# A change to a kernel

A Trainium2 kernel in raw Bass. Each change is traced through the code before it is run; then its result is given, and at the end why.

## The inputs

From the reference program:

~~~python
kernel_name = 'mk_recurrent_d2_jaxref_r8_ce2b8d'
~~~

The reference program's inputs, by name, type and shape:

~~~text
L0_attn_x: float32 [4, 1024, 256]
L0_attn_Wq: float32 [256, 256]
L0_attn_bq: float32 [256]
L0_attn_Bq: float32 [16, 256]
L0_attn_Aq: float32 [256, 16]
L0_attn_Wk: float32 [256, 256]
L0_attn_bk: float32 [256]
L0_attn_Bk: float32 [16, 256]
L0_attn_Ak: float32 [256, 16]
L0_attn_Wv: float32 [256, 256]
L0_attn_bv: float32 [256]
L0_attn_Bv: float32 [16, 256]
L0_attn_Av: float32 [256, 16]
L0_attn_Wo: float32 [256, 256]
L0_attn_bo: float32 [256]
L0_attn_Bo: float32 [16, 256]
L0_attn_Ao: float32 [256, 16]
L0_ffn_gate_w: float32 [32, 256]
L0_ffn_gate_bias: float32 [32]
L0_ffn_fc1_w: float32 [128, 256]
L0_ffn_fc2_w: float32 [256, 128]
L0_ffn_w1: float32 [32, 128, 128]
L0_ffn_w2: float32 [32, 128, 128]
L0_ffn_shared_up_w: float32 [512, 256]
L0_ffn_shared_down_w: float32 [256, 512]
L1_attn_Wq: float32 [2048, 256]
L1_attn_Wk: float32 [2048, 256]
L1_attn_Wv: float32 [2048, 256]
L1_attn_Wo: float32 [256, 2048]
L1_attn_bo: float32 [256]
L1_ffn_w1: float32 [704, 256]
L1_ffn_w2: float32 [704, 256]
L1_ffn_w3: float32 [256, 704]
~~~

## The kernel

This version passes the check below. Parts that the changes do not touch are left out, as marked.

~~~python
from contextlib import ExitStack
import numpy as np
import concourse.bass as bass
from concourse import mybir
F32 = mybir.dt.float32
FR = mybir.dt.float32r
BF16 = mybir.dt.bfloat16
ALU = mybir.AluOpType
ACT = mybir.ActivationFunctionType
AX = mybir.AxisListType
B, L, D = 4, 1024, 256
NTOK = B * L
CH = 512
NCH = NTOK // CH
E = 32
H0, D0 = 16, 16
H1, D1 = 32, 64
FF = 704
EPS = 1e-5
class Chain:
    def __init__(self, sem):
        self.sem, self.n, self.ops = sem, 0, []
    def __call__(self, fn, *waits, inc=True):
        self.ops.append((fn, waits, self.sem if inc else None, 1))
        self.n += inc
        return (self.sem, self.n)
    def dma(self, slot, out, in_, *waits):
        slot.n += 16
        self.ops.append((lambda e: e.dma_start(out, in_), waits, slot.sem, 16))
        return (slot.sem, slot.n)
    def wait(self, *waits):
        self.ops.append((None, waits, None, 0))
    def play(self, eng):
        met = {}
        def need(w):
            if w is None:
                return
            if isinstance(w, list):
                for x in w:
                    need(x)
                return
            sem, value = w
            if met.get(id(sem), 0) < value:
                eng.wait_ge(sem, value)
                met[id(sem)] = value
# ... lines 46 to 53 left out
    def __init__(self, sem):
        self.sem, self.n = sem, 0
class Buf:
    def __init__(self, ap, slot=None):
        self.ap, self.slot, self.free, self.ready = ap, slot, [], []
class Ring:
    def __init__(self, bufs):
        self.bufs, self.at = bufs, 0
    def take(self):
        b = self.bufs[self.at % len(self.bufs)]
        self.at += 1
        return b
class Phase:
    def __init__(self, nc, name):
        self.nc, self.name, self.ctx = nc, name, ExitStack()
        self.count = 0
    def __enter__(self):
        self.ctx.__enter__()
        self.T, self.V, self.S, self.G, self.Q = (
            Chain(self.sem(f"q{x}")) for x in ("pe", "ve", "ac", "po", "sp"))
        return self
    def sem(self, name):
        return self.ctx.enter_context(self.nc.semaphore(f"{self.name}_{name}"))
    def slot(self):
        self.count += 1
        return Slot(self.sem(f"d{self.count}"))
    def sb(self, name, shape, dt=F32):
        return self.ctx.enter_context(self.nc.sbuf_tensor(f"{self.name}_{name}", shape, dt))
    def ring(self, name, n, shape, dt=F32, dma=False):
        return Ring([Buf(self.sb(f"{name}{i}", shape, dt), self.slot() if dma else None) for i in range(n)])
    def play(self):
        with self.nc.Block() as block:
            for on, chain in ((block.sync, self.Q), (block.gpsimd, self.G), (block.scalar, self.S),
                              (block.tensor, self.T), (block.vector, self.V)):
                on(chain.play)
    def __exit__(self, *a):
        return self.ctx.__exit__(*a)
def mm(out, lhsT, rhs, start, stop):
    return lambda e: e.matmul(out, lhsT, rhs, start=start, stop=stop)
def act(out, in_, func, **kw):
    return lambda e: e.activation(out, in_, func, **kw)
def tt(out, a, b, op):
    return lambda e: e.tensor_tensor(out, a, b, op)
def ts(out, a, s1, s2, op0, op1=None):
    if op1 is None:
        return lambda e: e.tensor_scalar(out, a, s1, s2, op0)
    return lambda e: e.tensor_scalar(out, a, s1, s2, op0, op1)
def stt(out, a, s, b, op0, op1):
    return lambda e: e.scalar_tensor_tensor(out=out, in0=a, scalar=s, in1=b, op0=op0, op1=op1)
def copy(out, in_):
    return lambda e: e.tensor_copy(out, in_)
def spread(ap, axis, n):
    x = ap.unsqueeze(axis)
    shape = list(x.shape)
    shape[axis] = n
    return x.broadcast_to(shape)
def tr(out, in_, ident):
    return lambda e: e.transpose(out, in_, ident)
def mm3(T, out, lh, ll, rh, rl, first, last, *waits):
    T(mm(out, lh, rh, first, False), *waits, inc=False)
    T(mm(out, lh, rl, False, False), inc=False)
    return T(mm(out, ll, rh, False, last), inc=last)
def norm(P, M, xt, n, out, st, *waits):
    V, G = P.V, P.G
    stats, mv, var, rstd = st.ap
    now, half_ready = {}, M["half_ready"]
    def sums():
        ms = [V(lambda e, i=i: e.bn_stats(stats[:, i, :], xt[:, i, :]), *waits, st.free) for i in range(n)]
        ms = [V(lambda e, i=i: e.bn_aggr(mv[:, i, :], stats[:, i, :]), ms[i]) for i in range(n)]
        a = V(ts(var[:, 0:n], mv[:, 0:n, 1], EPS, None, ALU.add), ms)
        now["a"] = G(tt(rstd[:, 0:n], var[:, 0:n], M["half"][:, 0:n], ALU.pow), a, half_ready)
    def scale():
        st.free = [V(ts(out[:, i, :], xt[:, i, :], mv[:, i, 0:1], rstd[:, i:i + 1], ALU.subtract, ALU.mult),
                     now["a"]) for i in range(n)]
        return st.free
    return sums, scale
def first_half(nc, A, M, X):
    with Phase(nc, "f") as P:
        T, V, S, G, Q = P.T, P.V, P.S, P.G, P.Q
# ... lines 133 to 142 left out
        qfs = P.ring("qf", 2, [128, CH])
# ... lines 144 to 167 left out
        def load(c):
            b = xts.take()
            b.ready = [Q.dma(b.slot, b.ap[:, :, :], x_t[c], b.free)]
            return b
        def weights():
            def halves(n, part, src, *waits):
                h, l = M[f"{n}_h"][part], M[f"{n}_l"][part]
                a = S(act(h, src, ACT.Copy), *waits)
                return [a, V(tt(l, src, h.bitcast(F32), ALU.subtract), a)]
            al = slice(None)
# ... lines 178 to 199 left out
            def load_experts(k, *waits):
                m_1[k] = Q.dma(sl[k], r_1[k], A["w1T"][:, 8 * k:8 * k + 8, :], *waits)
# ... lines 202 to 207 left out
            def first():
                z = slice(E, 128)
                zs = [V(lambda e, n=n: e.memset(M[n][:, :, z].bitcast(F32), 0.0)) for n in ("wg_h", "wg_l")]
                got["wg"] = [zs, halves("wg", (al, al, slice(0, E)), r_f[:, :, 128:160], m_b)]
                got["wf"] = halves("wf", (al, al, al), r_f[:, :, 0:128], m_b)
                yTs.bufs[0].free = got["wg"][1] + got["wf"]
                got["bqk"] = [V(ts(M["bqk"][:, 0, :], bk[:, 0, :], 0.25, None, ALU.mult), m_b),
                              V(copy(M["bqk"][:, 1, :], bk[:, 1, :]), m_b)]
# ... lines 216 to 238 left out
            def shared_w():
                got["ws"] = halves("ws", (al, al, al), r_s, m_s)
                hss.bufs[0].free = got["ws"] + hss.bufs[0].free
            def experts(k):
                got[k] = halves("w1", (al, slice(8 * k, 8 * k + 8), al), r_1[k], m_1[k])
                b = hss.bufs[place[k][0]]
                b.free = b.free + got[k]
                if k == 1:
                    load_experts(3, got[1])
# ... lines 248 to 250 left out
        got = {}
# ... lines 252 to 254 left out
        def do_front(c):
# ... lines 256 to 268 left out
            xr = []
            def begin():
                f["ms"] = scale()
            def turn(k):
                pb = misc.take()
                for i in range(4):
                    m = T(tr(pb.ap[:, i * 128:(i + 1) * 128], xt.ap[:, i, k * 128:(k + 1) * 128], ident[:, :]),
                          f["ms"], got["w"], pb.free)
                xt.free = [m]
                a = S(act(xh.ap[:, k, :], pb.ap, ACT.Copy), m, xh.free)
                v = V(tt(xl.ap[:, k, :], pb.ap, xh.ap[:, k, :].bitcast(F32), ALU.subtract), a, xl.free)
                pb.free = [v]
                xr.extend([a, v])
            def gate():
                pb = misc.take()
                for k in range(2):
                    m = mm3(T, pb.ap, M["wg_h"][:, k, :], M["wg_l"][:, k, :], xh.ap[:, k, :], xl.ap[:, k, :],
                            k == 0, k == 1, list(xr), pb.free, got["wg"])
                sT = scT.take()
                a = S(act(sT.ap[:, :], pb.ap[0:E, :], ACT.Sigmoid), m, sT.free)
                pb.free = [a]
                f["sT"] = (sT, a)
            def gate_turn():
                sT, a = f["sT"]
                pb = misc.take()
                for i in range(4):
                    m = T(tr(pb.ap[:, i * E:(i + 1) * E], sT.ap[:, i * 128:(i + 1) * 128], ident[0:E, 0:E]),
                          a, pb.free)
                sT.free = [m]
                f["v"] = V(copy(sc.ap[:, :, :], pb.ap[:, 0:4 * E].rearrange("p (i e) -> p i e", e=E)), m, sc.free)
                pb.free = [f["v"]]
            def latent():
                pb = misc.take()
                for k in range(2):
                    m = mm3(T, pb.ap, M["wf_h"][:, k, :], M["wf_l"][:, k, :], xh.ap[:, k, :], xl.ap[:, k, :],
                            k == 0, k == 1, pb.free, got["wf"])
                a = S(act(lh.ap[:, :], pb.ap, ACT.Copy), m, lh.free)
                v2 = V(tt(ll.ap[:, :], pb.ap, lh.ap[:, :].bitcast(F32), ALU.subtract), a, ll.free)
                pb.free = [v2]
                f["lat"] = [a, v2]
            def qk(n, h):
                pb = misc.take()
                o = slice(n * 256 + h * 128, n * 256 + (h + 1) * 128)
                for k in range(2):
                    m = mm3(T, pb.ap, M["wqkv_h"][:, k, o], M["wqkv_l"][:, k, o], xh.ap[:, k, :],
                            xl.ap[:, k, :], k == 0, k == 1, pb.free, got["qk"[n]])
                qf, r1, aa = qfs.take(), r1s.take(), aas.take()
                a = S(act(qf.ap[:, :], pb.ap, ACT.Identity, bias=M["bqk"][:, n, h:h + 1]), m, qf.free, got["bqk"])
                pb.free = [a]
                v1 = V(copy(aa.ap[:, 0, :], qf.ap[:, :]), a, aa.free)
                g1 = G(tt(r1.ap[:, :], qf.ap[:, :], aa.ap[:, 0, :], ALU.subtract), v1, r1.free)
                qf.free = [g1]
                f["qk", n, h] = (r1, aa, v1, g1)
            def qk_rest(n, h):
                r1, aa, v1, g1 = f["qk", n, h]
                v3 = V(copy(aa.ap[:, 1, :], r1.ap[:, :]), g1)
                g2 = G(tt(aa.ap[:, 2, :], r1.ap[:, :], aa.ap[:, 1, :], ALU.subtract), v3)
                r1.free = [g2]
                dst = X["qk"][n, :, h * 128:(h + 1) * 128, c * CH:(c + 1) * CH].rearrange("s p t -> p s t")
                q = Q.dma(aa.slot, dst, aa.ap[:, :, :], v1, v3, g2)
                aa.free = [q]
                stores.append(q)
            def values(j):
                pb = misc.take()
                va = vas.take()
                vm = []
                for i in range(2):
                    t = slice((2 * j + i) * 128, (2 * j + i + 1) * 128)
                    for k in range(2):
                        m = mm3(T, pb.ap[:, i * 256:(i + 1) * 256], xh.ap[:, k, t], xl.ap[:, k, t],
                                M["wqkv_h"][:, k, 512:768], M["wqkv_l"][:, k, 512:768], k == 0, k == 1, pb.free,
                                got["v"])
                for i in range(2):
                    vm.append(V(tt(va.ap[:, i, :, 0:16],
                                   pb.ap[:, i * 256:(i + 1) * 256].rearrange("p (h d) -> p h d", d=16),
                                   M["bvb"][:, :].rearrange("p (h d) -> p h d", d=16), ALU.add),
                                m, va.free, va.ready, got["b"]))
                pb.free = vm
                dst = X["v"][c * CH + j * 256:c * CH + (j + 1) * 256, :].rearrange("(i p) f -> p i f", p=128)
                q = Q.dma(va.slot, dst, va.ap[:, :, :, :].rearrange("p i h d -> p i (h d)"), vm, va.ready)
                va.free = [q]
                stores.append(q)
# ... lines 351 to 363 left out
            def groups():
                v = f["v"]
                m = V(tt(g["sb_"][:, :, :], sc.ap[:, :, :], spread(M["gbb"][:, :], 1, 4), ALU.add),
                      v, gate_free[0])
                tops = [V(lambda e, i=i, j=j: e.max(g["m8"][:, 4 * i + j, :], g["sb_"][:, i, 8 * j:8 * j + 8]),
                          m, gate_free[0]) for i in range(4) for j in range(4)]
                f["tops"] = tops
            def chosen():
# ... lines 372 to 377 left out
                C = lambda n: g["cc"][:, :, n]
                W = lambda n: g["wn"][:, :, n]
# ... lines 380 to 392 left out
            def eight():
                a = f["a"]
                b_ = V(ts(g["nb"][:, :, :], g["sel"][:, :, :], -1.0, 1e30, ALU.add, ALU.mult), a)
                gr = lambda k: g[k][:, :, :].rearrange("p i (j s) -> p i j s", s=8)
                a = V(tt(gr("mk"), gr("sb_"), spread(g["sel"][:, :, :], 3, 8), ALU.mult), a)
                a = V(tt(gr("mk2"), gr("mk"), spread(g["nb"][:, :, :], 3, 8), ALU.add), a, b_)
                ts8 = [V(lambda e, i=i: e.max(g["t8"][:, i, :], g["mk2"][:, i, :]), a) for i in range(4)]
                rps = [V(lambda e, i=i: e.match_replace(out=g["rp"][:, i, :], in_to_replace=g["t8"][:, i, :],
                                                        in_values=g["mk2"][:, i, :], imm_value=-3e38), ts8[i])
                       for i in range(4)]
                f["rps"] = rps
            def weigh():
                rps = f["rps"]
                a = V(ts(g["tk"][:, :, :], g["rp"][:, :, :], -2e38, None, ALU.is_le), rps)
                a = V(tt(g["ww"][:, :, :], sc.ap[:, :, :], g["tk"][:, :, :], ALU.mult), a)
                sc.free = [a]
                b_ = V(lambda e: e.tensor_reduce(g["sm"][:, :], g["ww"][:, :, :], AX.X, ALU.add), a)
                b_ = V(lambda e: e.reciprocal(g["rc"][:, :], g["sm"][:, :]), b_)
                a = V(stt(cw.ap[:, :, :], g["ww"][:, :, :], 2.5, spread(g["rc"][:, :], 2, E),
                          ALU.mult, ALU.mult), b_, cw.free)
                gate_free[0] = [a]
                f["cw"] = a
# ... lines 415 to 425 left out
            def up(e):
                pb = hb.take()
                m = mm3(T, pb.ap, M["w1_h"][:, e, :], M["w1_l"][:, e, :], lh.ap[:, :], ll.ap[:, :], True, True,
                        pb.free, f["lat"], got[e // 8])
                rl, sq = rls.take(), sqs.take()
                a = S(act(rl.ap[:, :], pb.ap, ACT.Relu), m, rl.free)
                pb.free = [a]
                a = S(act(sq.ap[:, :], rl.ap[:, :], ACT.Square), a, sq.free)
                rl.free = [a]
                sq.ready = [a]
                return sq, m
# ... lines 437 to 463 left out
            def turn():
                y = f["y"]
                pb = misc.take()
                for i in range(4):
                    m = T(tr(pb.ap[:, i * 128:(i + 1) * 128], y.ap[:, i, :], ident[:, :]), f["ym"], pb.free)
                y.free = [m]
                yT = yTs.take()
                a = S(act(yT.ap[:, :], pb.ap, ACT.Copy), m, yT.free)
                pb.free = [a]
                f["yT"] = (yT, a)
# ... lines 474 to 526 left out
def first_attention(nc, A, M, X):
    QP = (0, 0, 1, 1, 0, 2)
    KP = (0, 1, 0, 1, 2, 0)
    KS, KX = 96, 99
    with Phase(nc, "a") as P:
        T, V, S, G, Q = P.T, P.V, P.S, P.G, P.Q
# ... lines 533 to 537 left out
        def spare():
            return pv_[1 - turn[0]]
# ... lines 540 to 581 left out
            def piece(j, t, h):
                pb = sb_.take()
                m = T(mm(pb.ap, q6.ap[0:KS, half, j, t * 128:(t + 1) * 128], k6.ap[0:KS, j, h * CH:(h + 1) * CH],
                         True, True), q6.ready, k6.ready, pb.free)
                v = V(lambda e: e.tensor_reduce(mx.ap[:, j * 4 + t, h:h + 1], pb.ap, AX.X, ALU.max, negate=True),
                      m, mx.free)
                pb.free = [v]
                got.append(v)
            def both():
                v = V(tt(nm.ap[:, :], mx.ap[:, :, 0], mx.ap[:, :, 1], ALU.min), got, nm.free)
                mx.free = nm.ready = [v]
# ... lines 593 to 611 left out
        def finish(b, half, oT, ready, place):
            out = []
            def load_x(t):
                xb = xbs.take()
                xb.ready = [Q.dma(xb.slot, xb.ap[:, :], A["x"][b * L + t * 128:b * L + (t + 1) * 128, :], xb.free)]
                return xb
# ... lines 618 to 632 left out
            def two(t):
                xb, av, v = hold[t]
                pb = place()
                for k in range(2):
                    m = T(tr(pb.ap[:, k * 128:(k + 1) * 128], av.ap[:, k * 128:(k + 1) * 128], ident[:, :]),
                          v, pb.free)
                av.free = [m]
                aT = aTs.take()
                a = S(act(aT.ap[:, :, :], pb.ap[:, 0:256].rearrange("p (k t) -> p k t", k=2), ACT.Copy), m, aT.free)
                pb.free = [a]
                hold[t] = [xb, aT, a]
# ... lines 644 to 699 left out
        oT, done = oTs.take(), [[], []]
# ... lines 701 to 737 left out
def gate_network(nc, A, M, X):
    with Phase(nc, "n") as P:
        T, V, S, G, Q = P.T, P.V, P.S, P.G, P.Q
        ps, ident = M["ps"], M["ident"]
        fq = [P.sb(f"fq{i}", [128, 2, 768], FR) for i in range(2)]
        f3 = P.sb("f3", [128, 6, 256], FR)
        raw = [P.sb(f"raw{i}", [128, 2, 768]) for i in range(2)] + [P.sb("raw3", [128, 6, 256])]
# ... lines 745 to 786 left out
        def do_front(c):
# ... lines 788 to 792 left out
            front[c] = (xh, xl, xr)
            def begin():
                f["ms"] = scale()
            def turn(k):
# ... lines 797 to 813 left out
        def do_body(c, side):
# ... lines 815 to 817 left out
            for n in range(6):
# ... lines 819 to 822 left out
                for f in range(2):
                    pb = ab.take()
                    for k in range(2):
                        T(mm(pb.ap, fq[f][:, k, o], xh.ap[:, k, :], k == 0, False), xr, wq, pb.free, inc=False)
                        m = T(mm(pb.ap, fq[f][:, k, o], xl.ap[:, k, :], False, k == 1), inc=k == 1)
                    pa.append((pb, m))
                sg, hf = sgs.take(), hfs.take()
                a = S(act(sg.ap[:, :], pa[0][0].ap, ACT.Sigmoid), pa[0][1], sg.free)
                pa[0][0].free = [a]
                v = V(tt(hf.ap[:, :], pa[1][0].ap, sg.ap[:, :], ALU.mult), a, pa[1][1], hf.free)
                pa[1][0].free = sg.free = [v]
                a = S(act(h_.ap[:, n, :], hf.ap[:, :], ACT.Copy), v, h_.free)
                v = V(tt(l_.ap[:, n, :], hf.ap[:, :], h_.ap[:, n, :].bitcast(F32), ALU.subtract), a, l_.free)
                hf.free = [v]
                hm += [a, v]
            xh.free, xl.free = [m, xh.store], [m, xl.store]
            return h_, l_, hm
        def do_tail(c, h_, l_, hm):
            for j in range(2):
# ... lines 842 to 848 left out
                sg, gq = sgs.take(), gqs.take()
                a = S(act(sg.ap[:, :], pb.ap, ACT.Sigmoid), m, sg.free)
                v = V(tt(gq.ap[:, :, :].rearrange("p i d -> p (i d)"), pb.ap, sg.ap[:, :], ALU.mult), a, gq.free)
                pb.free = sg.free = [v]
                r = c * CH + j * 256
# ... lines 854 to 856 left out
            h_.free = l_.free = [m]
        order = list(range(2, NCH)) + [0, 1]
        for n, ps_ in do_front(order[0]).items():
            for p in ps_:
                p()
        prev = None
        for i, c in enumerate(order):
            side = do_front(order[i + 1]) if i + 1 < NCH else {}
            now = (c, *do_body(c, side))
            if prev:
# ... lines 867 to 871 left out
def second_attention(nc, A, M, X, out):
    NP = H1 // 2
    NQ = L // 128
    with Phase(nc, "b") as P:
        T, V, S, G, Q = P.T, P.V, P.S, P.G, P.Q
        ps, ident = M["ps"], M["ident"]
        bank = [Buf(ps[:, i, :]) for i in range(8)]
        s_ = Ring(bank[0:3])
        pj = Ring(bank[3:5])
        t_ = Ring(bank[5:7])
        o_ = Ring(bank[7:8])
        cos, sin = P.sb("cos", [128, L]), P.sb("sin", [128, L])
        bob = P.sb("bob", [128, 256])
        maskf = P.sb("maskf", [128, 128])
        mask = P.sb("mask", [128, 128], BF16)
        identb = P.sb("identb", [128, 128], BF16)
        x = Buf((M["xh"], M["xl"]), P.slot())
        raws = P.ring("raw", 2, [128, 2, 256], dma=True)
        whs = P.ring("wh", 2, [128, 2, 256], FR)
        wls = P.ring("wl", 2, [128, 2, 256], FR)
        vraws = P.ring("vraw", 1, [128, 2, 256], dma=True)
        vhs = P.ring("vh", 1, [128, 2, 256], FR)
        vls = P.ring("vl", 1, [128, 2, 256], FR)
        qfs = P.ring("qf", 2, [128, L])
        rts = P.ring("rt", 2, [128, L])
        for r in rts.bufs:
            r.slots = [P.slot(), P.slot()]
        qps = Ring([Buf([P.sb(f"qp{n}{i}", [128, L], FR) for n in "hl"]) for i in range(2)])
        kds = Ring([Buf([P.sb(f"kd{n}{i}", [128, 2, L], FR) for n in "hl"]) for i in range(2)])
        vvs = P.ring("vv", 2, [128, NQ, 256])
        pps = P.ring("pp", 5, [128, 2, 256])
        pts = P.ring("pt", 4, [128, 4, 128])
        gps = P.ring("gp", 4, [128, L])
        oT = P.sb("oT", [128, NP // 2, L])
        oT_free = [[[], []] for _ in range(NP // 2)]
        wos = P.ring("wo", 1, [128, NP // 2, 256], dma=True)
        nms = P.ring("nm", 8, [128, 2])
        sms = P.ring("sm", 8, [128, 2])
        rcs = P.ring("rc", 8, [128, 2])
        gxs = P.ring("gx", 1, [128, 3, 256], dma=True)
        s1s = P.ring("s1", 1, [128, 256])
        s2s = P.ring("s2", 1, [128, 256])
        fos = P.ring("fo", 2, [128, 256], dma=True)
        c0 = P.slot()
        Q.dma(c0, cos[:, :], A["cos"])
        Q.dma(c0, sin[:, :], A["sin"])
        Q.dma(c0, maskf[:, :], A["mask"])
        mc = Q.dma(c0, bob[:, :], A["bo1"].partition_broadcast(128))
        mk = [V(copy(mask[:, :], maskf[:, :]), mc), V(copy(identb[:, :], ident[:, :]))]
        kz = []
        for b in kds.bufs:
            for k in b.ap:
                kz += [V(lambda e, k=k: e.memset(k[0:64, 1, :].bitcast(F32), 0.0)),
                       V(lambda e, k=k: e.memset(k[64:128, 0, :].bitcast(F32), 0.0))]
        for b in pps.bufs:
            b.ready = [G(lambda e, b=b: e.memset(b.ap[:, :, 0:64], 0.0))]
        stores = []
        w_qk = {n: A[f"W1{n}T"].rearrange("(c p) o -> p c o", p=128) for n in "qkv"}
        wo_t = A["W1oT"].rearrange("(n p) o -> p n o", p=128)
        def load_x(b):
            for s in range(2):
                m = Q.dma(x.slot, x.ap[s][:, :, :].bitcast(F32),
                          X["xT"][s, :, :, b * L:(b + 1) * L].rearrange("k p t -> p k t"), x.used)
            x.ready = [m]
        def load_w(p):
            r = raws.take()
            Q.dma(r.slot, r.ap[:, :, 0:128], w_qk["q"][:, :, p * 128:(p + 1) * 128], r.free)
            m = Q.dma(r.slot, r.ap[:, :, 128:256], w_qk["k"][:, :, p * 128:(p + 1) * 128], r.free)
            return split_w(r, whs.take(), wls.take(), m)
        def load_v(p):
            r = vraws.take()
            m = Q.dma(r.slot, r.ap[:, :, :], w_qk["v"][:, :, p * 128:(p + 2) * 128], r.free)
            return split_w(r, vhs.take(), vls.take(), m)
        def split_w(r, h, l, m):
            h.ready = []
            r.free = []
            def high():
                h.ready.append(S(act(h.ap[:, :, :], r.ap[:, :, :], ACT.Copy), m, h.free))
            def low(k):
                a = G(tt(l.ap[:, k, :], r.ap[:, k, :], h.ap[:, k, :].bitcast(F32), ALU.subtract), h.ready[0], l.free)
                r.free.append(a)
                h.ready.append(a)
            return h, l, [high, lambda: low(0), lambda: low(1)]
        def values(x, vw, vv, j):
            vh, vl = vw
            xh, xl = x.ap
            pb = pj.take()
            t = slice(j * 128, (j + 1) * 128)
            for k in range(2):
                m = mm3(T, pb.ap[:, 0:256], xh[:, k, t], xl[:, k, t], vh.ap[:, k, :], vl.ap[:, k, :],
                        k == 0, k == 1, x.ready, vh.ready, pb.free)
            a = S(act(vv.ap[:, j, :], pb.ap[:, 0:256], ACT.Copy), m, vv.free)
            pb.free = [a]
            vv.ready.append(a)
            vh.free = vl.free = x.used = [m]
        def project(x, w, res):
            h, l = w
            xh, xl = x.ap
            def qk(n, f, half):
                pb = pj.take()
                o = slice(n * 128, (n + 1) * 128)
                t = slice(half * CH, (half + 1) * CH)
                for k in range(2):
                    m = mm3(T, pb.ap, h.ap[:, k, o], l.ap[:, k, o], xh[:, k, t], xl[:, k, t], k == 0, k == 1,
                            x.ready, h.ready, pb.free)
                a = S(act(f.ap[:, t], pb.ap, ACT.Copy, scale=1.0 if n else 0.125), m, f.free)
                pb.free = [a]
                h.free = l.free = x.used = [m]
                rt = f.rt
                for i in range(4):
                    j = i ^ 1
                    rt.got[half] = Q.dma(rt.slots[half], rt.ap[32 * i:32 * i + 32, t], f.ap[32 * j:32 * j + 32, t],
                                         a, rt.free)
            def rope(n, f, half):
                rt = f.rt
                t = slice(half * CH, (half + 1) * CH)
                g = G(tt(rt.ap[:, t], rt.ap[:, t], sin[:, t], ALU.mult), rt.got[half], mc)
                v = V(tt(f.ap[:, t], f.ap[:, t], cos[:, t], ALU.mult), rt.got[half], mc)
                f.add[half] = [g, v]
            def add(n, f, half):
                rt = f.rt
                t = slice(half * CH, (half + 1) * CH)
                if half == 0:
                    f.to = (kds if n else qps).take()
                    f.to.ready = [[], []]
                    res["qk"[n]] = f.to
                a = V(tt(f.ap[:, t], f.ap[:, t], rt.ap[:, t], ALU.add), f.add[half])
                h = f.to.ap[0]
                if n == 0:
                    f.high[half] = [S(act(h[:, t], f.ap[:, t], ACT.Copy), a, f.to.free)]
                else:
                    f.high[half] = [S(act(h[64 * i:64 * i + 64, i, t], f.ap[64 * i:64 * i + 64, t], ACT.Copy), a,
                                      f.to.free) for i in range(2)]
                if half:
                    rt.free = [a]
            def low(n, f, half):
                t = slice(half * CH, (half + 1) * CH)
                h, l = f.to.ap
                if n == 0:
                    m = [G(tt(l[:, t], f.ap[:, t], h[:, t].bitcast(F32), ALU.subtract), f.high[half], f.to.free)]
                else:
                    m = [V(tt(l[64 * i:64 * i + 64, i, t], f.ap[64 * i:64 * i + 64, t],
                              h[64 * i:64 * i + 64, i, t].bitcast(F32), ALU.subtract), f.high[half], f.to.free)
                         for i in range(2)]
                f.to.ready[half] = f.high[half] + m
                f.done += f.to.ready[half]
                if half:
                    f.free = f.done
            fq, fk = qfs.take(), qfs.take()
            for f in (fq, fk):
                f.rt, f.add, f.high, f.done = rts.take(), [None, None], [None, None], []
                f.rt.got = [None, None]
            return [[lambda: qk(0, fq, 0)],
                    [lambda: qk(0, fq, 1)],
                    [lambda: rope(0, fq, 0), lambda: qk(1, fk, 0)],
                    [lambda: add(0, fq, 0), lambda: rope(0, fq, 1), lambda: qk(1, fk, 1)],
                    [lambda: low(0, fq, 0), lambda: add(0, fq, 1), lambda: rope(1, fk, 0)],
                    [lambda: low(0, fq, 1), lambda: add(1, fk, 0), lambda: rope(1, fk, 1)],
                    [lambda: low(1, fk, 0), lambda: add(1, fk, 1)],
                    [lambda: low(1, fk, 1)]]
        class Unit:
            pass
        def local_unit(b, p, i, res):
            u = Unit()
            q, kd, vv = res["q"], res["k"], res["vv"]
            v_in = list(vv.ready)
            qk_in = [r for z in (q, kd) for half in z.ready[:i // 4 + 1] for r in half]
            lo = max(0, 128 * i - 64)
            n = 128 * (i + 1) - lo
            half = p % 2
            chunks = [c for c in (0, 1) if i + c > 0]
            def first():
                pb = s_.take()
                sc = pb.ap[:, 0:2 * n].rearrange("p (h k) -> p h k", h=2)
                mm3(T, sc, *(z[:, i * 128:(i + 1) * 128] for z in q.ap), *(z[:, :, lo:lo + n] for z in kd.ap),
                    True, False, qk_in, kz, pb.free)
                m = T(mm(sc[:, :, n - 128:n], identb[:, :], spread(mask[:, :], 1, 2), False, True), mk)
                q.free = kd.free = [m]
                nm, sm = nms.take(), sms.take()
                v = V(lambda e: e.tensor_reduce(nm.ap[:, :], sc, AX.X, ALU.max, negate=True), m, nm.free)
                u.pp = pp = pps.take()
                es = [S(act(pp.ap[:, h, 256 - n:256], sc[:, h, :], ACT.Exp, bias=nm.ap[:, h:h + 1],
                            accum_out=sm.ap[:, h:h + 1]), v, pp.free, sm.free, pp.ready) for h in range(2)]
                pb.free = nm.free = es
                u.es, u.sm = es, sm
            def second():
                rc, sm, pp = rcs.take(), u.sm, u.pp
                v = V(lambda e: e.reciprocal(rc.ap[:, :], sm.ap[:, :]), u.es, rc.free)
                sm.free = [v]
                u.norm = [G(ts(pp.ap[:, h, 256 - n:256], pp.ap[:, h, 256 - n:256], rc.ap[:, h:h + 1], 1.0,
                               ALU.mult, ALU.mult), v) for h in range(2)]
                rc.free = u.norm
            def third():
                pp = u.pp
                pb = t_.take()
                for h in range(2):
                    for c in chunks:
                        at = (2 * c + h) * 128
                        m = T(tr(pb.ap[:, at:at + 128], pp.ap[:, h, c * 128:(c + 1) * 128], ident[:, :]),
                              u.norm, pp.ready, pb.free)
                pp.free = [m]
                u.pt = pt = pts.take()
                at = 256 * chunks[0]
                v = V(copy(pt.ap[:, :, :].rearrange("p a b -> p (a b)")[:, at:512], pb.ap[:, at:512]), m, pt.free)
                pb.free = [v]
                pt.ready = [v]
            def fourth():
# ... lines 1079 to 1081 left out
                for c in chunks:
                    for h in range(2):
                        m = T(mm(po.ap[64 * h:64 * h + 64, (i % 4) * 128:(i % 4 + 1) * 128],
                                 vv.ap[:, i - 1 + c, half * 128 + 64 * h:half * 128 + 64 * h + 64],
                                 u.pt.ap[:, 2 * c + h, :], c == chunks[0], c == 1),
                              u.pt.ready, v_in, po.free)
                u.pt.free = [m]
                if i == NQ - 1:
                    vv.free = [m]
                if i % 4 == 3:
                    evac(p, i // 4, po, m)
            u.stages = (first, second, third, fourth)
            return u
        def evac(p, half, po, m):
            sl = p % (NP // 2)
            a = S(act(oT[:, sl, half * CH:(half + 1) * CH], po.ap, ACT.Copy), m, oT_free[sl][half])
            po.free = [a]
            oT_ready[half].append(a)
        def global_unit(b, p, i, h, res):
            u = Unit()
            q, kd, vv = res["q"], res["k"], res["vv"]
# ... lines 1103 to 1127 left out
            def second():
                rc, sm, pp = rcs.take(), u.sm, u.pp
                v = V(lambda e: e.reciprocal(rc.ap[:, 0:1], sm.ap[:, 0:1]), u.es, rc.free)
                sm.free = [v]
                u.norm = [G(ts(pp.ap[:, 0:n], pp.ap[:, 0:n], rc.ap[:, 0:1], 1.0, ALU.mult, ALU.mult), v)]
                rc.free = u.norm
            def third():
                pp = u.pp
                u.pt = []
                for w in range(0, i + 1, 4):
                    pb = t_.take()
                    e = min(i + 1, w + 4)
                    for c in range(w, e):
                        m = T(tr(pb.ap[:, (c - w) * 128:(c - w + 1) * 128], pp.ap[:, c * 128:(c + 1) * 128],
                                 ident[:, :]), u.norm, pb.free)
                    pt = pts.take()
# ... lines 1144 to 1147 left out
                    pt.ready = [v]
                pp.free = [m]
            def fourth():
                if i % 4 == 0 and h == 0:
                    local_unit.o = o_.take()
                po = local_unit.o
                for c in range(i + 1):
                    at = (p % 2) * 128 + 64 * h
                    m = T(mm(po.ap[64 * h:64 * h + 64, (i % 4) * 128:(i % 4 + 1) * 128],
                             vv.ap[:, c, at:at + 64], u.pt[c // 4].ap[:, c % 4, :], c == 0, c == i),
                          u.pt[c // 4].ready, v_in, po.free)
                    u.pt[c // 4].free = [m]
                if i == NQ - 1 and h == 1:
                    vv.free = [m]
                if i % 4 == 3 and h == 1:
                    evac(p, i // 4, po, m)
            u.stages = (first, second, third, fourth)
# ... lines 1165 to 1167 left out
        def outputs(b, half):
            wo = wos.take()
            wo.ready = [Q.dma(wo.slot, wo.ap[:, :, :], wo_t[:, half * 8:half * 8 + 8, :], wo.free)]
            def piece(t):
# ... lines 1172 to 1178 left out
                pb = pj.take()
                ready = oT_ready[t // 4][-NP // 2:]
                for n in range(8):
                    m = T(mm(pb.ap[:, 0:256], oT[:, n, t * 128:(t + 1) * 128], wo.ap[:, n, :], n == 0, n == 7),
# ... lines 1183 to 1187 left out
                if not half:
                    v = V(tt(fo.ap[:, :], pb.ap[:, 0:256], bob[:, :], ALU.add), m, mc, fo.free)
                    pb.free = [v]
                    fo.free = [Q.dma(fo.slot, part, fo.ap[:, :], v, gxs.bufs[0].free)]
# ... lines 1192 to 1194 left out
                v = V(tt(s1.ap[:, :], pb.ap[:, 0:256], gx.ap[:, 2, :], ALU.add), m, gm, s1.free)
                pb.free = [v]
                v = V(tt(s2.ap[:, :], s1.ap[:, :], gx.ap[:, 0, :], ALU.mult), v, s2.free)
                s1.free = [v]
                v = V(tt(fo.ap[:, :], s2.ap[:, :], gx.ap[:, 1, :], ALU.add), v, fo.free)
                s2.free = gx.free = [v]
                fo.free = [Q.dma(fo.slot, out_d[r, :], fo.ap[:, :], v)]
                stores.append(fo.free[0])
            return [[lambda t=t: piece(t)] for t in range(8)]
        out_d = out
        parts = []
        turns = [(b, p) for b in range(B) for p in range(NP)]
        vw = load_v(0)
        w = load_w(0)
        for f in vw[2] + w[2]:
            f()
        res = {"vv": vvs.take()}
        res["vv"].ready = []
        work = project(x, w[:2], res)
        for i in range(8):
            for f in work[i]:
                f()
            values(x, vw[:2], res["vv"], i)
        w = load_w(1)
        for f in w[2]:
            f()
        vw = load_v(2)
        pipe = []
        side = []
        def step(unit, more):
            if unit is not None:
                unit.stages[0]()
            pipe.insert(0, unit)
            for f in more:
                f()
            for at, stage in ((1, 1), (3, 2), (4, 3)):
                if len(pipe) > at and pipe[at] is not None:
                    pipe[at].stages[stage]()
            del pipe[5:]
        for n, (b, p) in enumerate(turns):
            if p < NP - 1:
                units = [local_unit(b, p, i, res) for i in range(NQ)]
            else:
                units = [global_unit(b, p, i, h, res) for i in range(NQ) for h in range(2)]
            nxt = None
            work = [[] for _ in range(8)]
            if n + 1 < len(turns):
                nxt = dict(res)
                work = project(x, w[:2], nxt)
                if n + 2 < len(turns):
                    w = load_w(turns[n + 2][1])
                    work[6] += w[2][0:2]
                    work[7] += w[2][2:3]
                if p % 2 == 0 and n + 2 < len(turns):
                    vn = vvs.take()
                    vn.ready = []
                    work[0] += vw[2][0:2]
                    work[1] += vw[2][2:3]
                if p < NP - 2:
                    for i in range(4):
                        work[4 + i].append(lambda i=i, vn=vn, vw=vw: values(x, vw[:2], vn, p % 2 * 4 + i))
                elif p == NP - 2 and b + 1 < B:
                    work[4].append(lambda: load_x(b + 1))
                if p % 2:
                    nxt["vv"] = vn
            if len(units) > 8:
                later = [[lambda i=i, vn=vn, vw=vw: values(x, vw[:2], vn, i)] if nxt else [] for i in range(8)]
                work = [z for i in range(8) for z in (work[i], later[i])]
            for i, unit in enumerate(units):
                more = list(work[i])
                if side:
                    more += side.pop(0)
                step(unit, more)
            if p in (NP // 2 - 1, NP - 1):
                side = outputs(b, p // (NP // 2))
                if n + 1 == len(turns):
                    for z in side:
                        step(None, z)
            if nxt is not None:
                res = nxt
                if p % 2 and n + 3 < len(turns):
                    vw = load_v(turns[n + 3][1])
        Q.wait(*stores)
        P.play()
def build(nc, A, out):
    X = {
        "qk": nc.dram_tensor("qk_parts", [2, 3, 256, NTOK], BF16).ap(),
        "v": nc.dram_tensor("v_rows", [NTOK, H0 * 32], F32).ap(),
        "xT": nc.dram_tensor("xT_parts", [2, 2, 128, NTOK], F32).ap(),
        "x1": nc.dram_tensor("x1_rows", [NTOK, D], F32).ap(),
        "g2": nc.dram_tensor("g2_rows", [NTOK, D], F32).ap(),
        "part": nc.dram_tensor("part_rows", [L, D], F32).ap(),
    }
    with ExitStack() as ctx:
        def sb(name, shape, dt=F32):
            return ctx.enter_context(nc.sbuf_tensor(name, shape, dt))
        M = {
            "ps": ctx.enter_context(nc.psum_tensor("ps", [128, 8, 512], F32)),
            "ident": sb("ident", [128, 128]),
            "half": sb("half", [128, 8]),
# ... lines 1295 to 1297 left out
        with ExitStack() as c0:
            M["g"] = c0.enter_context(nc.sbuf_tensor("g", [128, 32, 256], F32))
            M["wo"] = c0.enter_context(nc.sbuf_tensor("wo", [128, 2, 256], F32))
            M["bob"] = c0.enter_context(nc.sbuf_tensor("bob", [128, 256], F32))
            with ExitStack() as c1:
                def sb1(name, shape, dt=F32):
                    return c1.enter_context(nc.sbuf_tensor(name, shape, dt))
# ... lines 1305 to 1324 left out
def tail_only(nc, A, out):
    X = {
        "xT": nc.dram_tensor("xT_parts", [2, 2, 128, NTOK], F32).ap(),
        "x1": nc.dram_tensor("x1_rows", [NTOK, D], F32).ap(),
        "part": nc.dram_tensor("part_rows", [L, D], F32).ap(),
        "g2": nc.dram_tensor("g2_rows", [NTOK, D], F32).ap(),
    }
    with ExitStack() as ctx:
        M = {
            "ps": ctx.enter_context(nc.psum_tensor("ps", [128, 8, 512], F32)),
            "ident": ctx.enter_context(nc.sbuf_tensor("ident", [128, 128], F32)),
            "xh": ctx.enter_context(nc.sbuf_tensor("xh", [128, 2, L], FR)),
            "xl": ctx.enter_context(nc.sbuf_tensor("xl", [128, 2, L], FR)),
            "half": ctx.enter_context(nc.sbuf_tensor("half", [128, 8], F32)),
        }
        with ExitStack() as c0:
            M["g"] = c0.enter_context(nc.sbuf_tensor("g", [128, 32, 256], F32))
# ... lines 1342 to 1350 left out
def dump(nc, M, out):
    with Phase(nc, "z") as P:
        sl = P.slot()
        P.Q.wait(P.Q.dma(sl, out.rearrange("(n p) d -> p n d", p=128), M["g"][:, :, :]))
        P.play()
STOP = 0
def layout(inputs):
    def t(a):
        return np.ascontiguousarray(np.asarray(a).T)
# ... lines 1360 to 1385 left out
    cos, sin = np.cos(ang), np.sin(ang)
# ... lines 1387 to 1391 left out
def kernel(**inputs):
    from concourse import bacc
    from concourse.bass_utils import run_bass_kernel_spmd
    nc = bacc.Bacc("TRN2", target_bir_lowering=False, num_devices=1)
    arrays, A = {}, {}
    for name, a in layout(inputs).items():
        arrays[f"in_{name}"] = a
        A[name] = nc.dram_tensor(f"in_{name}", a.shape, mybir.dt.from_np(a.dtype), kind="ExternalInput").ap()
    out = nc.dram_tensor("out_0", (NTOK, D), F32, kind="ExternalOutput").ap()
    build(nc, A, out)
    r = run_bass_kernel_spmd(nc, [arrays], core_ids=[0])
    return r.results[0]["out_0"].reshape(B, L, D)
~~~

## The check

Each version is built for the chip and then run in the instruction-level simulator with its race detector on. The run must end, and the outputs must be finite and agree with the reference within bounds. A version can fail by a data race, a semaphore race, a deadlock, NaN or inf, wrong values, a read of memory that it has not written, or a refusal by the build. The simulator fills memory that was never written with NaN and refuses most reads of bytes that still belong to an earlier tile. The race detector takes semaphore waits and drains, with what follows from them, as order. Queue order serves between TensorE's matmuls and transposes, except in the row-tile case below; on another engine it does not order a compute instruction's write after an earlier compute instruction's read, whatever the distance. It also counts as data races, when nothing orders them, two engines on one PSUM bank and 32-partition quadrant, reads included; two matmuls from different row tiles of one tiling mode into one bank and quadrant; and two Pool instructions in which different Q7 cores both read or both write the same 16 partitions, the cores being counted from each operand's start partition. A wait on an engine's compute instruction covers its earlier compute instructions. Most reads of SBUF or PSUM bytes last written under another tensor's name are refused, padding included.

## Change 1, to the kernel above

~~~diff
--- before.py
+++ after.py
@@ -886,20 +886,20 @@
         mask = P.sb("mask", [128, 128], BF16)
         identb = P.sb("identb", [128, 128], BF16)
         x = Buf((M["xh"], M["xl"]), P.slot())
-        raws = P.ring("raw", 2, [128, 2, 256], dma=True)
+        raws = P.ring("raw", 1, [128, 2, 256], dma=True)
         whs = P.ring("wh", 2, [128, 2, 256], FR)
         wls = P.ring("wl", 2, [128, 2, 256], FR)
         vraws = P.ring("vraw", 1, [128, 2, 256], dma=True)
         vhs = P.ring("vh", 1, [128, 2, 256], FR)
         vls = P.ring("vl", 1, [128, 2, 256], FR)
-        qfs = P.ring("qf", 2, [128, L])
+        qfs = P.ring("qf", 3, [128, L])
         rts = P.ring("rt", 2, [128, L])
         for r in rts.bufs:
             r.slots = [P.slot(), P.slot()]
         qps = Ring([Buf([P.sb(f"qp{n}{i}", [128, L], FR) for n in "hl"]) for i in range(2)])
         kds = Ring([Buf([P.sb(f"kd{n}{i}", [128, 2, L], FR) for n in "hl"]) for i in range(2)])
         vvs = P.ring("vv", 2, [128, NQ, 256])
-        pps = P.ring("pp", 5, [128, 2, 256])
+        pps = P.ring("pp", 4, [128, 2, 256])
         pts = P.ring("pt", 4, [128, 4, 128])
         gps = P.ring("gp", 4, [128, L])
         oT = P.sb("oT", [128, NP // 2, L])
@@ -964,71 +964,74 @@
             pb.free = [a]
             vv.ready.append(a)
             vh.free = vl.free = x.used = [m]
+        class Part:
+            pass
         def project(x, w, res):
             h, l = w
             xh, xl = x.ap
             def qk(n, f, half):
+                if half == 0:
+                    f.raw, f.rt = qfs.take(), rts.take()
+                    f.got, f.add, f.high, f.done = [None, None], [None, None], [None, None], []
                 pb = pj.take()
                 o = slice(n * 128, (n + 1) * 128)
                 t = slice(half * CH, (half + 1) * CH)
                 for k in range(2):
                     m = mm3(T, pb.ap, h.ap[:, k, o], l.ap[:, k, o], xh[:, k, t], xl[:, k, t], k == 0, k == 1,
                             x.ready, h.ready, pb.free)
-                a = S(act(f.ap[:, t], pb.ap, ACT.Copy, scale=1.0 if n else 0.125), m, f.free)
+                src, rt = f.raw.ap, f.rt
+                a = S(act(src[:, t], pb.ap, ACT.Copy, scale=1.0 if n else 0.125), m, f.raw.free)
                 pb.free = [a]
                 h.free = l.free = x.used = [m]
-                rt = f.rt
                 for i in range(4):
                     j = i ^ 1
-                    rt.got[half] = Q.dma(rt.slots[half], rt.ap[32 * i:32 * i + 32, t], f.ap[32 * j:32 * j + 32, t],
-                                         a, rt.free)
+                    f.got[half] = Q.dma(rt.slots[half], rt.ap[32 * i:32 * i + 32, t], src[32 * j:32 * j + 32, t],
+                                        a, rt.free)
             def rope(n, f, half):
-                rt = f.rt
                 t = slice(half * CH, (half + 1) * CH)
-                g = G(tt(rt.ap[:, t], rt.ap[:, t], sin[:, t], ALU.mult), rt.got[half], mc)
-                v = V(tt(f.ap[:, t], f.ap[:, t], cos[:, t], ALU.mult), rt.got[half], mc)
+                g = G(tt(f.rt.ap[:, t], f.rt.ap[:, t], sin[:, t], ALU.mult), f.got[half], mc)
+                v = V(tt(f.raw.ap[:, t], f.raw.ap[:, t], cos[:, t], ALU.mult), f.got[half], mc)
                 f.add[half] = [g, v]
             def add(n, f, half):
-                rt = f.rt
+                src, rt = f.raw.ap, f.rt
                 t = slice(half * CH, (half + 1) * CH)
                 if half == 0:
                     f.to = (kds if n else qps).take()
                     f.to.ready = [[], []]
                     res["qk"[n]] = f.to
-                a = V(tt(f.ap[:, t], f.ap[:, t], rt.ap[:, t], ALU.add), f.add[half])
+                a = V(tt(src[:, t], src[:, t], rt.ap[:, t], ALU.add), f.add[half])
                 h = f.to.ap[0]
                 if n == 0:
-                    f.high[half] = [S(act(h[:, t], f.ap[:, t], ACT.Copy), a, f.to.free)]
+                    f.high[half] = [S(act(h[:, t], src[:, t], ACT.Copy), a, f.to.free)]
                 else:
-                    f.high[half] = [S(act(h[64 * i:64 * i + 64, i, t], f.ap[64 * i:64 * i + 64, t], ACT.Copy), a,
+                    f.high[half] = [S(act(h[64 * i:64 * i + 64, i, t], src[64 * i:64 * i + 64, t], ACT.Copy), a,
                                       f.to.free) for i in range(2)]
+                f.to.ready[half] = list(f.high[half])
                 if half:
                     rt.free = [a]
-            def low(n, f, half):
+            def low(n, f, half, i=0):
+                src = f.raw.ap
                 t = slice(half * CH, (half + 1) * CH)
                 h, l = f.to.ap
                 if n == 0:
-                    m = [G(tt(l[:, t], f.ap[:, t], h[:, t].bitcast(F32), ALU.subtract), f.high[half], f.to.free)]
+                    m = G(tt(l[:, t], src[:, t], h[:, t].bitcast(F32), ALU.subtract), f.high[half], f.to.free)
                 else:
-                    m = [V(tt(l[64 * i:64 * i + 64, i, t], f.ap[64 * i:64 * i + 64, t],
-                              h[64 * i:64 * i + 64, i, t].bitcast(F32), ALU.subtract), f.high[half], f.to.free)
-                         for i in range(2)]
-                f.to.ready[half] = f.high[half] + m
-                f.done += f.to.ready[half]
-                if half:
-                    f.free = f.done
-            fq, fk = qfs.take(), qfs.take()
-            for f in (fq, fk):
-                f.rt, f.add, f.high, f.done = rts.take(), [None, None], [None, None], []
-                f.rt.got = [None, None]
-            return [[lambda: qk(0, fq, 0)],
-                    [lambda: qk(0, fq, 1)],
-                    [lambda: rope(0, fq, 0), lambda: qk(1, fk, 0)],
-                    [lambda: add(0, fq, 0), lambda: rope(0, fq, 1), lambda: qk(1, fk, 1)],
-                    [lambda: low(0, fq, 0), lambda: add(0, fq, 1), lambda: rope(1, fk, 0)],
-                    [lambda: low(0, fq, 1), lambda: add(1, fk, 0), lambda: rope(1, fk, 1)],
-                    [lambda: low(1, fk, 0), lambda: add(1, fk, 1)],
-                    [lambda: low(1, fk, 1)]]
+                    m = V(tt(l[64 * i:64 * i + 64, i, t], src[64 * i:64 * i + 64, t],
+                             h[64 * i:64 * i + 64, i, t].bitcast(F32), ALU.subtract), f.high[half], f.to.free)
+                f.to.ready[half].append(m)
+                f.done.append(m)
+                if half and i == n:
+                    f.raw.free = f.done
+            fq, fk = Part(), Part()
+            return ([[lambda: qk(1, fk, 0)], [lambda: qk(1, fk, 1)]],
+                    [[lambda: qk(0, fq, 0), lambda: rope(1, fk, 0)],
+                     [lambda: qk(0, fq, 1), lambda: rope(1, fk, 1)],
+                     [lambda: add(1, fk, 0), lambda: rope(0, fq, 0)],
+                     [lambda: add(1, fk, 1), lambda: rope(0, fq, 1)],
+                     [lambda: add(0, fq, 0), lambda: low(1, fk, 0, 0)],
+                     [lambda: add(0, fq, 1), lambda: low(1, fk, 0, 1), lambda: low(0, fq, 0)],
+                     [lambda: low(1, fk, 1, 0), lambda: low(0, fq, 1)],
+                     [lambda: low(1, fk, 1, 1)]])
         class Unit:
             pass
         def local_unit(b, p, i, res):
@@ -1204,20 +1207,25 @@
         out_d = out
         parts = []
         turns = [(b, p) for b in range(B) for p in range(NP)]
+        def ready(i):
+            h, l, pieces = load_w(turns[i][1])
+            res = {}
+            return pieces, res, *project(x, (h, l), res)
+        w = [ready(0)]
         vw = load_v(0)
-        w = load_w(0)
-        for f in vw[2] + w[2]:
+        for f in w[0][0] + vw[2]:
             f()
-        res = {"vv": vvs.take()}
-        res["vv"].ready = []
-        work = project(x, w[:2], res)
-        for i in range(8):
-            for f in work[i]:
+        res = w[0][1]
+        vn = res["vv"] = vvs.take()
+        vn.ready = []
+        for i, z in enumerate(w[0][2] + w[0][3]):
+            for f in z:
                 f()
-            values(x, vw[:2], res["vv"], i)
-        w = load_w(1)
-        for f in w[2]:
-            f()
+            if i >= 2:
+                values(x, vw[:2], vn, i - 2)
+        w = ready(1)
+        for z in w[0] + [f for z in w[2] for f in z]:
+            z()
         vw = load_v(2)
         pipe = []
         side = []
@@ -1238,28 +1246,31 @@
                 units = [global_unit(b, p, i, h, res) for i in range(NQ) for h in range(2)]
             nxt = None
             work = [[] for _ in range(8)]
+            begin = []
             if n + 1 < len(turns):
-                nxt = dict(res)
-                work = project(x, w[:2], nxt)
+                nxt, begin, work = w[1], (w[2] if p == NP - 1 else []), w[3]
                 if n + 2 < len(turns):
-                    w = load_w(turns[n + 2][1])
-                    work[6] += w[2][0:2]
-                    work[7] += w[2][2:3]
+                    w = ready(n + 2)
+                    work[2] += w[0][0:2]
+                    work[3] += w[0][2:3]
+                    if p != NP - 2:
+                        work[6] += w[2][0]
+                        work[7] += w[2][1]
                 if p % 2 == 0 and n + 2 < len(turns):
                     vn = vvs.take()
                     vn.ready = []
                     work[0] += vw[2][0:2]
                     work[1] += vw[2][2:3]
                 if p < NP - 2:
-                    for i in range(4):
-                        work[4 + i].append(lambda i=i, vn=vn, vw=vw: values(x, vw[:2], vn, p % 2 * 4 + i))
+                    for i, at in enumerate((2, 3, 4, 5, 5) if p % 2 else (4, 5, 5)):
+                        work[at].append(lambda i=i, vn=vn, vw=vw: values(x, vw[:2], vn, p % 2 * 3 + i))
                 elif p == NP - 2 and b + 1 < B:
-                    work[4].append(lambda: load_x(b + 1))
-                if p % 2:
-                    nxt["vv"] = vn
+                    work[2].append(lambda: load_x(b + 1))
+                nxt["vv"] = vn if p % 2 else res["vv"]
             if len(units) > 8:
                 later = [[lambda i=i, vn=vn, vw=vw: values(x, vw[:2], vn, i)] if nxt else [] for i in range(8)]
-                work = [z for i in range(8) for z in (work[i], later[i])]
+                work = [[f for z in begin for f in z]] + [z for i in range(8) for z in (work[i], later[i])]
+                work = work[:15] + [work[15] + work[16]]
             for i, unit in enumerate(units):
                 more = list(work[i])
                 if side:
~~~

### Trace

1. The hunks, in order.
   - `raws` goes from 2 buffers to 1, so one DMA semaphore goes with it.
   - `qfs` goes from 2 to 3, and `pps` from 5 to 4.
   - `project` is rewritten. A `Part` object holds `raw`, `rt`, `got`, `add`, `high`, `done`. Ring takes move into `qk(…, half == 0)`, `low` is split per 64-partition half, K goes before Q, and two lists are returned (2 and 8 entries).
   - Startup is rewritten around `ready(i)`.
   - The turn loop uses `begin`, new places for weight splitting and `values`, an earlier `load_x`, and a different `vv` hand-over.

2. Space. `raw` gives back 2·256·4 = 2048 bytes and `pp` 2048, while `qf` takes L·4 = 4096. The net is 0 bytes per partition, so the build has the same total.

3. `pps` with 4 buffers. Unit j takes a buffer in `first` at step j. `third` runs at pipe index 3, step j+3, and sets `pp.free = [m]`. Unit j+4 takes the same buffer in step j+4. Is the free mark recorded by then? Yes, one step earlier, and `es` waits for `pp.free`. Columns 0:64 are zeroed per buffer with `b.ready`, and later writes start at 256-n ≥ 64, so the zeros last. For i = 0 only chunk 1 is transposed, so stale columns 64:128 are not read.

4. `raws` with one buffer. `load_w` issues DMAs with `r.free`, then `split_w` binds a new empty list that `low(0)` and `low(1)` fill. The risk is a second `load_w` before both lows are traced. Startup: `ready(0)`, then `w[0][0]` is played, then `ready(1)`, whose pieces are played at once. Turn 0 calls `ready(2)`, with pieces in `work[2]` and `work[3]`; turn 1 calls `ready(3)` after them. The list holds two Pool marks each time, and those lows wait for `h.ready[0]`, the Scalar read of the same buffer. The slot's waits (32, 64, …) are therefore passed before the next increments.

5. `whs`/`wls` (2 each). `ready(n+2)` uses the slot of turn n's weights. Their last matmul is `qk(0, fq, 1)` in `work[1]` of turn n-1. `high` in `work[2]` of turn n reads `h.free` when called, so it waits for that. `qk(1, fk, 0)` for n+2 is appended to `work[6]`, after all three pieces, so `h.ready` is complete.

6. `qfs` with 3 buffers. The take order is fk0:0, fq0:1, fk1:2, fq1:0, fk2:1, fq2:2, fk3:0.
   - fk2 is taken in turn 0 `work[6]`; fq0 freed buffer 1 at startup.
   - fq2 is taken in turn 1 `work[0]`; fk1 freed buffer 2 in turn 0 `work[7]` (`low(1, fk, 1, 1)`, where `half and i == n` holds).
   - fk3 is taken in turn 1 `work[6]`; fq1 freed buffer 0 in turn 0 `work[6]` (`low(0, fq, 1)`, i = 0 = n).

   Two buffers would not have covered fk2 beside fq1 and fk1; three do.

7. `f.done` now holds only the low marks, no longer the Scalar highs. Can the next Scalar write into `raw` pass an earlier Scalar read? Each low waits for `f.high[half]`, both entries for K, and both halves' lows are in `done`. The DMA read precedes `rope` through `f.got`, then `add`, `high` and `low`. The waits carry every reader.

8. `rts`. The takes alternate, fk on rt0 and fq on rt1. `add(1, fk, 1)` in `work[3]` sets rt0's `free`; the next fk takes it in `work[6]`. `add(0, fq, 1)` in `work[5]` frees rt1 before the next turn's `work[0]`. The new DMAs wait for that Vector mark, which follows both `rope` ops, so each 4×16 count on `rt.slots[half]` has been waited for before more arrives.

9. Ready lists. `add` sets `f.to.ready[half] = list(f.high[half])`, then each low appends. `qk_in` is formed at the start of the next turn. The last low is in `work[7]`, so K has 2 highs + 2 lows per half and Q 1 + 1. The destination in `kds`/`qps` last served turn n-1 when turn n prepares n+1; its `kd.free`/`q.free` come from `first` calls of turn n-1, already traced. Local first sets them visibly; the body of the global first is left out, but its position is stage 0 as before.

10. `values` counts. Even p: places (4,5,5) give blocks 0,1,2. Odd p: five places with `p % 2 * 3 + i` give 3 to 7. All eight are covered before `nxt["vv"] = vn` is used. The earliest write into a reused `vv` is even `work[4]`. The previous owner's last `fourth` is at step 3 of that turn and sets `vv.free`. Is step 3 before step 4's values? Yes. Odd `work[2]` comes a turn later.

11. x across batches. In turn 13, `values` end at `work[5]`, and `qk(1)` for turn 15 runs in `work[6]`, `work[7]`. In turn 14, `qk(0)` for turn 15 runs in `work[0]`, `work[1]`; `load_x(b + 1)` is in `work[2]` and waits for `x.used`, the last of those matmuls. `p != NP - 2` keeps turn 16's K projection out of turn 14; it becomes `begin` in turn 15, with `x.ready` of the new load. Weights of turn 16 were split in turn 14 `work[2:4]`. Turn 15 plays begin, `work[i]`, `later[i]`: 17 lists folded to 16, matching 16 units. The take order stays fk16, fq16, fk17.

12. Does `if nxt` fail because `res` starts as `{}`? `nxt["vv"]` is assigned before the `len(units) > 8` test, so the dictionary is not empty.

13. Ends. At n = 61, `ready(63)` is made and its K lists appended. At n = 62 no new `ready`, `work = w[3]`, `vv` carries over. At n = 63 `nxt` is None and the lists are empty. `vw`: loaded at n = 59 for p = 14, split at n = 60, blocks at 60 and 61. The single `vh` is rewritten only after the previous `values` mark in `vh.free`.

14. Startup has 2 + 8 lists; `values` runs at i = 2 to 9 as blocks 0 to 7. `ready(1)` then plays K's two `qk`, and turn 0 continues with `qk(0)`. `rope(1, fk, 0)` finds `f.got` set.

15. Deadlock. Every new wait names a mark already returned in trace order, and all queues are filled in that order, so no cycle can form. Operands are unchanged in kind: `low` for K still has both inputs starting at partition 64i, and Pool touches only SBUF. PSUM use through `pj` still goes by `pb.free`.

16. Weighing. No fault is found. The riskiest new access is the Scalar write of `fk` into a `qf` buffer in `work[6]`, while both current parts are live. The third buffer and `f.raw.free = f.done` close it, with the single raw weight buffer next, closed by `r.free.append(a)`. The forecast is that the version passes.

Verdict before the run: it passes the check (chance of passing: 92 in 100).

### Result

The version passed the check.

## Why change 1 passed

A near version failed with a data race:

~~~text
RaceCondition: Single-core race (core 0)
WRITE(b_vv1) without proper synchronization with prior op READ(b_vv1) which is PE instruction #9520, but this WRITE is only synchronized with PE instructions through #9503.
Prior Instruction I-35162 :  PE Matmult out=[dt.float32@ps_set+3968:[[4096, 64], [1, 128]]] in=[dt.float32@b_pt0_set:[[512, 128], [1, 128]], dt.float32@b_vv1_set+128:[[2048, 128], [1, 64]]] start_tensor_calc=True stop_tensor_calc=False tile_size=(128, 64) tile_position=(0, 0)  update:S[b_qpe]++1
[cut]
~~~

From that version to this one:

~~~diff
--- before.py
+++ after.py
@@ -1263,6 +1263,6 @@
                     work[1] += vw[2][2:3]
                 if p < NP - 2:
-                    for i in range(4):
-                        work[2 + i].append(lambda i=i, vn=vn, vw=vw: values(x, vw[:2], vn, p % 2 * 4 + i))
+                    for i, at in enumerate((2, 3, 4, 5, 5) if p % 2 else (4, 5, 5)):
+                        work[at].append(lambda i=i, vn=vn, vw=vw: values(x, vw[:2], vn, p % 2 * 3 + i))
                 elif p == NP - 2 and b + 1 < B:
                     work[2].append(lambda: load_x(b + 1))
~~~

Reuse of a `vv` buffer is the tightest place. `step` plays `more` before the older units' stages, so the last unit's `fourth` of the previous turn is traced in step 3, after that step's `more`. The write in `values` waits for its own matmul, which covers earlier PE instructions, and for `vv.free` as then recorded. It cannot cover a `fourth` traced later.

The near version put `values` at `work[2 + i]`. On an even turn, blocks 0 and 1 were written in steps 2 and 3. After a local turn this is harmless: the late units read only blocks 5 to 7. After the global turn, the last two units (i = 7, h = 0 and 1) read every block.

The message fits that. `b_vv1_set+128` is block 0 of an odd p at h = 0. `ps_set+3968` is bank 7, column 384, so i % 4 is 3. A local unit reading block 0 has i at most 1, so the reader is global, likely i = 7. The write was ordered only through #9503, and the read is #9520.

`(4, 5, 5)` starts even turns at step 4, after both `fourth` calls. The odd turns' `(2, 3, 4, 5, 5)` write the same buffer one turn later. The rule, that a compute instruction's write needs a wait or an explicit drain covering every earlier read, comes from the check and the message.

On a chip. No chip run of this version is shown, and a pass in the simulator leaves that open.

The trace in hindsight. The forecast was right. Step 10 decided it: it put the last `fourth` at step 3 and the earliest even write at `work[4]`, which is exactly what separates the two versions. The final step ranked the `qf` buffer as riskiest instead, a less tight place. Recounting the 0-byte space change, the three-buffer `qfs` order, the 17 lists folded to 16 and the eight value blocks agrees with the code. Step 9 leaned on the left-out body of the global `first`. The pass settles that doubt for the simulator.

To carry over. When work that overwrites a ring buffer is moved to an earlier pipeline step, find the step that traces the last reader, including whether side work runs before the stages within it, and check the unit kind that reads every block.
